# A change to a kernel

A Trainium2 kernel in raw Bass. Each change is traced through the code before it is run; then its result is given, and at the end why.

## The inputs

The reference program's inputs, by name, type and shape:

~~~text
x: float32 [4, 256, 256]
ctx_1024: float32 [4, 256, 128]
L0_xattn_in_proj_w: float32 [256, 128]
L0_xattn_conv_w: float32 [256, 4]
L0_xattn_conv_b: float32 [256]
L0_xattn_x_proj_w: float32 [40, 256]
L0_xattn_dt_proj_w: float32 [256, 8]
L0_xattn_dt_proj_b: float32 [256]
L0_xattn_A_log: float32 [256, 16]
L0_xattn_D: float32 [256]
L0_ffn_w_gate: float32 [1024, 256]
L0_ffn_w_up: float32 [1024, 256]
L0_ffn_w_down: float32 [256, 1024]
L1_xattn_in_proj_w: float32 [256, 128]
L1_xattn_conv_w: float32 [256, 1, 4]
L1_xattn_conv_b: float32 [256]
L1_xattn_x_proj_w: float32 [40, 256]
L1_xattn_dt_proj_w: float32 [256, 8]
L1_xattn_dt_proj_b: float32 [256]
L1_xattn_A_log: float32 [256, 16]
L1_xattn_D: float32 [256]
L1_ffn_gate_w: float32 [256, 8]
L1_ffn_w1: float32 [8, 256, 176]
L1_ffn_w3: float32 [8, 256, 176]
L1_ffn_w2: float32 [8, 176, 256]
~~~

## The kernel

This version passes the check below. Parts that the changes do not touch are left out, as marked.

~~~python
import numpy as np
import concourse.bass as bass
from concourse import mybir
from contextlib import ExitStack
P = 128
B, L, DX = 4, 256, 256
TOK = B * L
TT = L // P
DM, DI, DS, DR, DC = 128, 256, 16, 8, 4
HV = DI // P
NG, NM = 4, 4
GC = P // NG
W = NM * L
NPASS = 2 * B
BP = HV * NG
NBLK = NPASS * BP
NR = 8
KX = DX // P
HID = 1024
NE, EI = 8, 176
MOE = NE * EI
EPS = 1e-5
NPART = 3
PADW = DC - 1 + L
BIG = 1.0e18
ACT_FLOOR = -1e-15
UNITS = [(0, 0, 1), (0, 1, 1), (0, 2, 2), (1, 0, 2), (1, 2, 2)]
def pass_of(i):
    lay, b0, _ = UNITS[i]
    return lay * B + b0
def unit_of(p):
    return max(i for i in range(len(UNITS)) if pass_of(i) <= p)
def tiles_of(p):
    return HID // P if p < B else MOE // P
def groups_of(p):
    return (tiles_of(p) + 1) // 2
def group(p, j):
    return range(2 * j, min(2 * j + 2, tiles_of(p)))
def first_group(p):
    return sum(groups_of(i) for i in range(p))
HIDDEN_ON_POOL = ({1, 3}, {1, 3}, {1, 3}, {1, 3}, set(), set(), set(), set())
WEIGH_ON_POOL = {4, 5, 6}
def hidden_on_pool(p, j):
    return j in HIDDEN_ON_POOL[p]
def weigh_on_pool(p):
    return p in WEIGH_ON_POOL
CONV = ((-20, -20), (0, 1), (4, 6), (8, 10), (12, 14))
CONV_SILU = (-19, 2, 7, 11, 15)
PREP = dict(project_x=0, keep_x=1, project_dt=2, dt_abs=3, dt_exp=4, dt_ln=4, dt_more=4, lost=5, log=6, delta=7,
            delta_u=8)
PREP_AT = (-18, 3, 18, 50, 82)
GATE = dict(gate_stats=1, gate_aggr=2, gate_shift=2, gate_silu=5)
AFTER = dict(turn_y=3, add_y=4, ffn_stats=4, ffn_aggr=5, ffn_shift=5, ffn_norm=6, turn_x=7, keep_xt=7)
NET = 8
ROUTE = dict(route=9, top2=10, route_exp=11, route_w=12, turn_w=13, keep_w=14)
WEIGHT = 14
def schedule():
    at = {}
    def put(slot, *step):
        at.setdefault(slot, []).append(step)
    for i in range(len(UNITS)):
        for h in range(HV):
            put(CONV[i][h], "conv", i, h)
            put(CONV_SILU[i], "conv_silu", i, h)
        for name, off in PREP.items():
            put(PREP_AT[i] + off, name, i)
    for q in range(NPASS // 2):
        for name, off in GATE.items():
            put(32 * q + off, name, q)
    for p in range(NPASS):
        e = 16 * (p + 1)
        for name, off in AFTER.items():
            put(e + off, name, p)
        n, moe = groups_of(p), p >= B
        k = e + NET
        for j in range(n):
            put(k, "gate", p, j)
            put(k + 1, "tanh", p, j)
            put(k + 1, "silu", p, j)
            put(k + 1, "up", p, j)
            if hidden_on_pool(p, j):
                put(k + 2, "keep_up", p, j)
            put(k + 2, "hidden", p, j)
            if moe:
                r = max(e + WEIGHT + j, k + 2)
                put(r, "weight", p, j)
                if weigh_on_pool(p):
                    put(r + 1, "keep_weight", p, j)
                put(r + 1, "weigh", p, j)
            if (p, j) == (B - 1, n - 1):
                put(k + 1, "fetch", 0)
                put(k + 2, "fetch", 1)
            k += 2
        if moe:
            for name, off in ROUTE.items():
                put(e + off, name, p)
            k += 1
        for t in range(TT):
            put(k, "down", p, t)
            k += 2
        put(k, "add_down", p)
        if p == B - 1:
            put(k, "fetch", 2)
    return at
AT = schedule()
SLOTS = range(min(AT), max(AT) + 1)
READER = {"conv": "conv_silu", "project_x": "keep_x", "project_dt": "dt_more", "turn_y": "add_y", "turn_x": "keep_xt",
          "route": "top2", "turn_w": "keep_w", "gate": "silu", "up": "hidden", "weight": "weigh", "down": "add_down"}
def bank_uses():
    slot_of = {step: slot for slot, steps in AT.items() for step in steps}
    uses, ready, count = {}, [min(AT)] * 3, [0] * 7
    for slot in SLOTS:
        if slot == 2 * NBLK + 1:
            ready += [2 * NBLK - 1] * 4
        for kind, p, *at in AT.get(slot, []):
            if kind not in READER or (kind == "down" and at[0]):
                continue
            pair = kind == "project_dt"
            for i in range(2) if pair else at[:1] if kind != "down" else (None,):
                use = (kind, p) if i is None else (kind, p, i)
                reader = ("keep_weight" if kind == "weight" and weigh_on_pool(p) else
                          "keep_up" if kind == "up" and hidden_on_pool(p, at[0]) else READER[kind])
                b = ready.index(min(ready))
                uses[use] = (b, count[b])
                count[b] += 1
                ready[b] = slot_of[(reader, p) if pair or i is None else (reader,) + use[1:]]
            if not pair and kind != "down" and not at:
                use = (kind, p)
                b = ready.index(min(ready))
# ... lines 130 to 133 left out
USE = bank_uses()
def build(nc, x, ctx_t, in_proj_t, conv_w, channel, x_proj_t, dt_proj_t, a_log, w_gate_t, w_up_t, w_down_t,
          route_w, w1_t, w3_t, w2_t, sel_sum, ident, sel_weight, small, bc_rows, out):
    f32, bf16, u32 = mybir.dt.float32, mybir.dt.bfloat16, mybir.dt.uint32
    ALU, ACT = mybir.AluOpType, mybir.ActivationFunctionType
    ctx = ExitStack()
    with ctx:
        def sb(name, shape, dt=f32):
            return ctx.enter_context(nc.sbuf_tensor(name, shape, dt))
        def sem(name):
            return ctx.enter_context(nc.semaphore(name))
        xs = sb("xs", [P, TOK // P, DX])
        ctxt = sb("ctxt", [P, B, PADW])
        chan = sb("chan", [P, 2, HV, 3])
        xpr = sb("xpr", [P, 2, HV, DR + 2 * DS])
        dtp = sb("dtp", [DR, 2, HV, P])
# ... lines 150 to 166 left out
        xdbl = sb("xdbl", [DR + 2 * DS, 2 * L])
        mag = sb("mag", [P, HV, 2 * L])
        pos = sb("pos", [P, HV, 2 * L])
        val = sb("val", [P, 2, HV, 2 * L])
        spread = sb("spread", [P, HV, NG, 2, L])
        ring = sb("ring", [P, NR, NM, L])
# ... lines 173 to 201 left out
        hp = [ctx.enter_context(nc.psum_tensor(f"hp{i}", [P, NM, L], f32)) for i in range(2)]
        yps = ctx.enter_context(nc.psum_tensor("yps", [P, HV, L], f32))
        gen = [ctx.enter_context(nc.psum_tensor(f"gen{i}", [P, 2 * L], f32))[:] for i in range(3)]
# ... lines 205 to 207 left out
        in_taps1, in_ctx0, in_ctx1 = sem("in_taps1"), sem("in_ctx0"), sem("in_ctx1")
        in_w = [sem(f"in_{n}") for n in ("w1", "w3", "w2")]
        zeroed, wconv_made, a_exp, a_made, diag_made, selw_made = (sem(n) for n in (
            "zeroed", "wconv_made", "a_exp", "a_made", "diag_made", "selw_made"))
        bank_full = [sem(f"bank_full{i}") for i in range(7)]
        bank_read = [sem(f"bank_read{i}") for i in range(7)]
        mag_ready, exp_ready, ln_ready, more_ready = (sem(n) for n in (
            "mag_ready", "exp_ready", "ln_ready", "more_ready"))
        lost_ready, log_ready, delta_ready, du_ready = (sem(n) for n in (
            "lost_ready", "log_ready", "delta_ready", "du_ready"))
        bc_stored = sem("bc_stored")
        rep_in = [sem(f"rep_in{i}") for i in range(2)]
        spread_in = [[sem(f"spread_in{h}{g}") for g in range(NG)] for h in range(HV)]
        decayed, weighted, scanned, c_weighted, y_summed, y_gated = (sem(n) for n in (
            "decayed", "weighted", "scanned", "c_weighted", "y_summed", "y_gated"))
        half_set = sem("half_set")
        stats_made, aggregated, var_ready, rstd_ready, shift_ready = (
            [sem(f"{n}_{norm}") for norm in ("gate", "ffn")]
            for n in ("stats_made", "aggregated", "var_ready", "rstd_ready", "shift_ready"))
        gate_ready, ffn_normed, tanh_ready = (sem(n) for n in ("gate_ready", "ffn_normed", "tanh_ready"))
        routed, route_expd, weights_made = (sem(n) for n in ("routed", "route_expd", "weights_made"))
        weighed, pool_hidden, stored, dve_step = (sem(n) for n in ("weighed", "pool_hidden", "stored", "dve_step"))
        block = ctx.enter_context(nc.Block())
        def full(eng, use):
            b, n = USE[use]
            eng.wait_ge(bank_full[b], n + 1)
            return gen[b]
        def free(ins, use):
            ins.then_inc(bank_read[USE[use][0]], 1)
        def wait_read(eng, use):
            b, n = USE[use]
            eng.wait_ge(bank_read[b], n + 1)
        def block_of(k):
            p, r = divmod(k, BP)
            return (p, *divmod(r, NG))
        def group_use(n):
            p = max(i for i in range(NPASS) if first_group(i) <= n)
            return p, n - first_group(p)
        def pool_groups(p, j):
            before = sum(len(HIDDEN_ON_POOL[i]) for i in range(p))
            return before + sum(j is None or i <= j for i in HIDDEN_ON_POOL[p])
        def pool_weighed(p, j):
            return sum(groups_of(i) for i in sorted(WEIGH_ON_POOL) if i < p) + j + 1
        def wait_hidden(eng, p, j):
            if hidden_on_pool(p, j):
                eng.wait_ge(pool_hidden, pool_groups(p, j))
            else:
                wait_read(eng, ("up", p, j))
        def wait_final(eng, p, j):
            if p < B:
                wait_hidden(eng, p, j)
            elif weigh_on_pool(p):
                eng.wait_ge(weighed, pool_weighed(p, j))
            else:
                wait_read(eng, ("weight", p, j))
        def cols(i):
            _, b0, nb = UNITS[i]
            return slice(L * (b0 % 2), L * (b0 % 2) + L * nb)
        def ucols(i):
            _, b0, nb = UNITS[i]
            return slice(L * b0, L * (b0 + nb))
        def hidden_cols(p, j):
            return hid[:, p % 2, group(p, j)[0]:group(p, j)[-1] + 1, :]
        def wide(tile, p, j):
            return tile[:, 0:len(group(p, j)), :]
        def narrow(ps, p, j):
            return ps[:, 0:L * len(group(p, j))].rearrange("p (a n) -> p a n", n=L)
        def val_chain(eng, alu, i, stage):
            c, halves = cols(i), slice(0, HV)
            if stage == "lost":
                eng.wait_ge(more_ready, 2 * i + 1)
                if i == 0:
                    alu.scalar_tensor_tensor(out=val[:, 1, halves, c], in0=val[:, 1, halves, c], scalar=-1.0,
                                             in1=mag[:, halves, c], op0=ALU.add, op1=ALU.subtract)\
                        .then_inc(lost_ready, 1)
                else:
                    alu.tensor_tensor(val[:, 1, halves, c], val[:, 1, halves, c], mag[:, halves, c], ALU.add)\
                        .then_inc(lost_ready, 1)
            elif stage == "log":
                eng.wait_ge(ln_ready, i + 1)
                eng.wait_ge(lost_ready, i + 1)
                alu.tensor_tensor(val[:, 0, halves, c], val[:, 0, halves, c], val[:, 1, halves, c],
                                  ALU.add if i else ALU.subtract).then_inc(log_ready, 1)
            elif stage == "delta":
                eng.wait_ge(log_ready, i + 1)
                for h in range(HV):
                    wait_read(eng, ("project_dt", i, h))
                alu.tensor_tensor(val[:, 0, halves, c], val[:, 0, halves, c], pos[:, halves, c], ALU.add)\
                    .then_inc(delta_ready, 1)
            else:
                eng.wait_ge(delta_ready, i + 1)
                alu.tensor_tensor(val[:, 1, halves, c], val[:, 0, halves, c], u[:, UNITS[i][0], halves, ucols(i)],
                                  ALU.mult).then_inc(du_ready, 1)
                eng.wait_ge(du_ready, 2 * i + 1)
                nb = UNITS[i][2]
                alu.memset(val[:, 0, halves, c].rearrange("p h (b l) -> p h b l", b=nb)[:, :, :, 0:1], BIG)\
                    .then_inc(du_ready, 1)
        @block.sync
        def _(sync):
            sync.dma_start(taps[:, 0:HV], conv_w[0:1, 0:HV].to_broadcast([P, HV, DC, P])).then_inc(in_taps, 16)
            sync.dma_start(inp, in_proj_t).then_inc(in_proj, 16)
            sync.dma_start(ctxt[:, 0, DC - 1:], ctx_t[:, 0:L]).then_inc(in_ctx0, 16)
            sync.dma_start(xpr[:], x_proj_t).then_inc(in_par, 16)
            sync.dma_start(chan[:], channel).then_inc(in_par, 16)
            sync.dma_start(dtp[:], dt_proj_t).then_inc(in_par, 16)
            sync.dma_start(aneg[:], a_log).then_inc(in_par, 16)
            sync.dma_start(ctxt[:, 1:, DC - 1:], ctx_t[:, L:].rearrange("p (b l) -> p b l", b=B - 1))\
                .then_inc(in_ctx1, 16)
            sync.dma_start(taps[:, HV:], conv_w[0:1, HV:].to_broadcast([P, HV, DC, P])).then_inc(in_taps1, 16)
            sync.dma_start(idn[:], ident).then_inc(in_sel, 16)
            sync.dma_start(sely[:], sel_sum).then_inc(in_sel, 16)
            sync.dma_start(xs[:], x).then_inc(in_x, 16)
            sync.dma_start(selw32, sel_weight).then_inc(in_moe, 16)
            sync.dma_start(sml[:], small).then_inc(in_moe, 16)
            sync.dma_start(rw[:], route_w).then_inc(in_moe, 16)
            def store_bc(i):
                wait_read(sync, ("project_x", i))
                lay, _, nb = UNITS[i]
                sync.dma_start(bc_rows[lay, :, ucols(i)], xdbl[DR:, 0:L * nb]).then_inc(bc_stored, 16)
            def load_rep(p):
                lay, b = divmod(p, B)
                sync.wait_ge(bc_stored, 16 * (unit_of(p) + 1))
                if p >= 2:
                    sync.wait_ge(weighted, BP * (p - 1))
                    sync.wait_ge(c_weighted, BP * (p - 1))
                for i in range(NM):
                    src = bc_rows[lay, :, L * b:L * (b + 1)].rearrange("(q m i) l -> i q m l", q=2, i=NM)[i:i + 1]
                    sync.dma_start(bcrep[GC * i:GC * (i + 1), p % 2], src.to_broadcast([GC, 2, NM, L]))\
                        .then_inc(rep_in[p % 2], 16)
            def fill(p, h, g):
                b = p % B
                if p >= 1:
                    k = BP * (p - 1) + NG * h + g
                    sync.wait_ge(decayed, k + 1)
                    sync.wait_ge(weighted, k + 1)
                for i in range(NM):
                    sync.dma_start(spread[GC * i:GC * (i + 1), h, g],
                                   val[GC * g:GC * (g + 1), :, h, L * (b % 2):L * (b % 2 + 1)])\
                        .then_inc(spread_in[h][g], 16)
            for p in range(NPASS):
                if pass_of(unit_of(p)) == p:
                    store_bc(unit_of(p))
                load_rep(p)
                sync.wait_ge(du_ready, 2 * (unit_of(p) + 1))
                for h in range(HV):
                    for g in range(NG):
                        fill(p, h, g)
                if p == 0:
                    sync.dma_start(wg, w_gate_t).then_inc(in_ffn, 16)
                    sync.dma_start(wu, w_up_t).then_inc(in_ffn, 16)
                    sync.dma_start(wc[:, 0:HID // P, :], w_down_t).then_inc(in_ffn, 16)
            for p in range(B, NPASS):
                wait_read(sync, ("down", p))
# ... lines 361 to 364 left out
        def _(pe):
            def claim(use):
                b, n = USE[use]
                if n >= 1:
                    pe.wait_ge(bank_read[b], n)
                elif b >= 3:
                    pe.wait_ge(c_weighted, NBLK)
                return gen[b]
            def done(ins, use):
                ins.then_inc(bank_full[USE[use][0]], 1)
            def conv(i, h):
                lay, b0, nb = UNITS[i]
                pe.wait_ge(zeroed, 1)
                pe.wait_ge(in_ctx0, 16)
                if i >= 1:
                    pe.wait_ge(in_ctx1, 16)
                pe.wait_ge(wconv_made, lay * HV + h + 1)
                ps = claim(("conv", i, h))
                for k in range(DC):
                    last = nc.tensor.matmul(ps[:, 0:L * nb], wconv[:, lay * HV + h, k, :],
                                            ctxt[:, b0:b0 + nb, k:k + L], start=(k == 0), stop=(k == DC - 1))
                done(last, ("conv", i, h))
            def project_x(i):
                lay, _, nb = UNITS[i]
                for h in range(HV):
                    wait_read(pe, ("conv", i, h))
                pe.wait_ge(in_par, 64)
                ps = claim(("project_x", i))
                for h in range(HV):
                    last = nc.tensor.matmul(ps[0:DR + 2 * DS, 0:L * nb], xpr[:, lay, h, :], u[:, lay, h, ucols(i)],
                                            start=(h == 0), stop=(h == HV - 1))
                done(last, ("project_x", i))
            def project_dt(i):
                lay, _, nb = UNITS[i]
                wait_read(pe, ("project_x", i))
                for h in range(HV):
                    ps = claim(("project_dt", i, h))
                    done(nc.tensor.matmul(ps[:, 0:L * nb], dtp[:, lay, h, :], xdbl[0:DR, 0:L * nb],
                                          start=True, stop=True), ("project_dt", i, h))
            def sum_half(p, h):
                lay, b = divmod(p, B)
                n = 2 * p + h
                if n == 0:
                    pe.wait_ge(diag_made, 1)
                if n >= 1:
                    pe.wait_ge(y_gated, n)
                nc.tensor.matmul(yps[:, h, :], ddiag[:, lay * HV + h, :], u[:, lay, h, L * b:L * (b + 1)],
                                 start=True, stop=False, skip_group_check=True)
                pe.wait_ge(c_weighted, NG * (n + 1))
# ... lines 414 to 418 left out
            def turn_y(p):
                pe.wait_ge(y_gated, HV * (p + 1))
                ps = claim(("turn_y", p))
                for t in range(TT):
                    for h in range(HV):
                        last = nc.tensor.transpose(ps[:, t * DX + h * P:t * DX + (h + 1) * P],
                                                   sz[:, p % 2, h, t * P:(t + 1) * P], idn[:])
                done(last, ("turn_y", p))
            def turn_x(p):
                pe.wait_ge(ffn_normed, TT * (p + 1))
                ps = claim(("turn_x", p))
                for k in range(KX):
                    for t in range(TT):
                        last = nc.tensor.transpose(ps[:, k * L + t * P:k * L + (t + 1) * P],
                                                   xn[:, p % 2, t, k * P:(k + 1) * P], idn[:])
                done(last, ("turn_x", p))
            def route(p):
                wait_read(pe, ("turn_x", p))
                pe.wait_ge(in_moe, 48)
                ps = claim(("route", p))
                for t in range(TT):
                    for k in range(KX):
                        last = nc.tensor.matmul(ps[:, t * NE:(t + 1) * NE], xnt[:, p % 2, k, t * P:(t + 1) * P],
                                                rw[:, k, :], start=(k == 0), stop=(k == KX - 1))
                done(last, ("route", p))
            def turn_w(p):
                pe.wait_ge(weights_made, p - B + 1)
                ps = claim(("turn_w", p))
                for t in range(TT):
                    last = nc.tensor.transpose(ps[0:NPART * NE, t * P:(t + 1) * P],
                                               wprt[:, t].rearrange("p k e -> p (k e)"), idn[:])
                done(last, ("turn_w", p))
            def gate_or_up(p, j, which):
                if which == "gate" and j == 0:
                    wait_read(pe, ("turn_x", p))
                    if p == 0:
                        pe.wait_ge(in_ffn, 48)
                if p == B and j == 0:
                    pe.wait_ge(in_w[which == "up"], 16)
                w = ((wg, wu) if p < B else (w1, w3))[which == "up"]
                ps = claim((which, p, j))
                for a, t in enumerate(group(p, j)):
# ... lines 461 to 464 left out
            def weight(p, j):
                if j == 0:
                    pe.wait_ge(selw_made, 1)
                    wait_read(pe, ("turn_w", p))
                ps = claim(("weight", p, j))
                for a, t in enumerate(group(p, j)):
                    last = nc.tensor.matmul(ps[:, a * L:(a + 1) * L], selw[:, t * P:(t + 1) * P], wts[:],
                                            start=True, stop=True)
                done(last, ("weight", p, j))
            def down(p, t):
                if t == 0 and p == B:
                    pe.wait_ge(in_w[2], 16)
                ps = gen[USE[("down", p)][0]] if t else claim(("down", p))
                for j in range(groups_of(p)):
                    if t == 0:
                        wait_final(pe, p, j)
                    for k in group(p, j):
                        last = nc.tensor.matmul(ps[:, t * DX:(t + 1) * DX], hid[:, p % 2, k, t * P:(t + 1) * P],
                                                wc[:, k, :], start=(k == 0), stop=(k == tiles_of(p) - 1))
                if t == TT - 1:
                    done(last, ("down", p))
            for slot in SLOTS:
                n, r = divmod(slot - 9, 8)
                if r == 0 and 0 <= n < 2 * NPASS:
                    sum_half(*divmod(n, HV))
                for kind, p, *at in AT.get(slot, []):
                    if kind == "conv":
                        conv(p, *at)
                    elif kind == "project_x":
                        project_x(p)
                    elif kind == "project_dt":
                        project_dt(p)
                    elif kind == "turn_y":
                        turn_y(p)
                    elif kind == "turn_x":
                        turn_x(p)
                    elif kind == "route":
                        route(p)
                    elif kind == "turn_w":
                        turn_w(p)
                    elif kind == "gate" or kind == "up":
                        gate_or_up(p, at[0], kind)
                    elif kind == "weight":
                        weight(p, at[0])
                    elif kind == "down":
                        down(p, *at)
        @block.scalar
        def _(act):
            def conv_silu(i, h):
                ps = full(act, ("conv", i, h))
                lay, _, nb = UNITS[i]
                if i == 0 and h == 0:
                    act.wait_ge(in_par, 64)
                free(nc.scalar.activation(u[:, lay, h, ucols(i)], ps[:, 0:L * nb], ACT.Silu,
                                          bias=chan[:, lay, h, 0:1]), ("conv", i, h))
            def keep_x(i):
                if i >= 1:
                    act.wait_ge(bc_stored, 16 * i)
                ps = full(act, ("project_x", i))
                n = L * UNITS[i][2]
                free(nc.scalar.activation(xdbl[:, 0:n], ps[0:DR + 2 * DS, 0:n], ACT.Copy), ("project_x", i))
            def dt_abs(i):
                lay, _, nb = UNITS[i]
                if i >= 1:
                    act.wait_ge(lost_ready, i)
                for h in range(HV):
                    ps = full(act, ("project_dt", i, h))
                    nc.scalar.activation(mag[:, h, cols(i)], ps[:, 0:L * nb], ACT.Abs, bias=chan[:, lay, h, 1:2])\
                        .then_inc(mag_ready, 1)
            def dt_exp(i):
                act.wait_ge(mag_ready, HV * (i + 1))
                nc.scalar.activation(mag[:, :, cols(i)], mag[:, :, cols(i)], ACT.Exp, scale=-1.0).then_inc(exp_ready, 1)
            def dt_ln(i):
                act.wait_ge(exp_ready, i + 1)
                p = pass_of(i)
                for b in range(p, p + UNITS[i][2]):
                    if b >= 2:
                        for h in range(HV):
                            for g in range(NG):
                                act.wait_ge(spread_in[h][g], 16 * NM * (b - 1))
                nc.scalar.activation(val[:, 0, :, cols(i)], mag[:, :, cols(i)], ACT.Ln, bias=1.0).then_inc(ln_ready, 1)
            def dt_more(i):
                lay, _, nb = UNITS[i]
                nc.scalar.activation(val[:, 1, :, cols(i)], mag[:, :, cols(i)], ACT.Copy, bias=1.0)\
                    .then_inc(more_ready, 1)
                if i >= 1:
                    act.wait_ge(more_ready, 2 * i)
                    nc.scalar.activation(val[:, 1, :, cols(i)], val[:, 1, :, cols(i)], ACT.Copy, bias=1.0, scale=-1.0)\
                        .then_inc(more_ready, 1)
                    act.wait_ge(delta_ready, i)
                for h in range(HV):
                    ps = full(act, ("project_dt", i, h))
                    free(nc.scalar.activation(pos[:, h, cols(i)], ps[:, 0:L * nb], ACT.Relu, bias=chan[:, lay, h, 1:2]),
                         ("project_dt", i, h))
            def decay(k, part):
                p, h, g = block_of(k)
                if part == 0:
                    if k == 0:
                        act.wait_ge(a_made, 1)
                    if k >= 2:
                        act.wait_ge(c_weighted, k - 1)
                    act.wait_ge(spread_in[h][g], 16 * NM * (p + 1))
                for m in (2 * part, 2 * part + 1):
                    a = ((p // B * HV + h) * NG + g) * NM + m
                    ins = nc.scalar.activation(hp[k % 2][:, m, :], spread[:, h, g, 0, :], ACT.Exp, scale=aneg[:, a:a + 1])
                if part == 1:
                    ins.then_inc(decayed, 1)
            def fetch(i):
                w, to, use = ((w1_t, w1, ("gate", B - 1, groups_of(0) - 1)), (w3_t, w3, ("up", B - 1, groups_of(0) - 1)),
                              (w2_t, wc[:], ("down", B - 1)))[i]
                full(act, use)
                act.dma_start(to, w).then_inc(in_w[i], 16)
            def gate_silu(q):
                act.wait_ge(shift_ready[0], q + 1)
                if q >= 1:
                    full(act, ("turn_y", 2 * q - 1))
                for t in range(2 * TT):
                    a, h = divmod(t, HV)
                    nc.scalar.activation(sz[:, a, h, :], xs[:, 2 * TT * (q % 2) + t, :], ACT.Silu,
                                         bias=shift[0][:, t:t + 1], scale=rstd[0][:, t:t + 1]).then_inc(gate_ready, 1)
            def ffn_norm(p):
                act.wait_ge(shift_ready[1], p + 1)
                if p >= 2:
                    full(act, ("turn_x", p - 2))
                for t in range(TT):
                    nc.scalar.activation(xn[:, p % 2, t, :], xs[:, TT * (p % B) + t, :], ACT.Identity,
                                         bias=shift[1][:, t:t + 1], scale=rstd[1][:, t:t + 1]).then_inc(ffn_normed, 1)
            def keep_xt(p):
                if p >= 2:
                    full(act, ("up", p - 2, groups_of(p - 2) - 1))
                ps = full(act, ("turn_x", p))
                free(nc.scalar.activation(xnt[:, p % 2].rearrange("p k n -> p (k n)"), ps, ACT.Copy), ("turn_x", p))
            def tanh(p, j):
                n = first_group(p) + j
                ps = full(act, ("gate", p, j))
                if n >= 2:
                    wait_hidden(act, *group_use(n - 2))
                nc.scalar.activation(wide(th[:, n % 2], p, j), narrow(ps, p, j), ACT.Tanh, scale=0.5)\
                    .then_inc(tanh_ready, 1)
            def keep_up(p, j):
                i = pool_groups(p, j) - 1
                if i >= 2:
                    act.wait_ge(pool_hidden, i - 1)
                ps = full(act, ("up", p, j))
                free(nc.scalar.activation(wide(upc[:, i % 2], p, j), narrow(ps, p, j), ACT.Copy, scale=0.5), ("up", p, j))
            def keep_weight(p, j):
                n = pool_weighed(p, j) - 1
                if n >= 2:
                    act.wait_ge(weighed, n - 1)
                ps = full(act, ("weight", p, j))
                free(nc.scalar.activation(wide(wgt[:, n % 2], p, j), narrow(ps, p, j), ACT.Copy), ("weight", p, j))
            act.wait_ge(in_par, 64)
            nc.scalar.activation(aneg[:], aneg[:], ACT.Exp).then_inc(a_exp, 1)
            nc.scalar.preload_act_table_set("silu_and_others")
            for slot in SLOTS:
                k, part = divmod(slot + 2, 2)
                if 0 <= k < NBLK:
                    decay(k, part)
                for kind, p, *at in AT.get(slot, []):
                    if kind == "conv_silu":
                        conv_silu(p, *at)
                    elif kind == "keep_x":
                        keep_x(p)
                    elif kind == "dt_abs":
                        dt_abs(p)
                    elif kind == "dt_exp":
                        dt_exp(p)
                    elif kind == "dt_ln":
                        dt_ln(p)
                    elif kind == "dt_more":
                        dt_more(p)
                    elif kind == "fetch":
                        fetch(p)
                    elif kind == "gate_silu":
                        gate_silu(p)
                    elif kind == "ffn_norm":
                        ffn_norm(p)
                    elif kind == "keep_xt":
                        keep_xt(p)
                    elif kind == "keep_up":
                        keep_up(p, at[0])
                    elif kind == "keep_weight":
                        keep_weight(p, at[0])
                    elif kind == "tanh":
                        tanh(p, at[0])
                    elif kind == "route_exp":
                        act.wait_ge(routed, p - B + 1)
                        nc.scalar.activation(e21[:], d21[:], ACT.Exp).then_inc(route_expd, 1)
                    elif kind == "keep_w":
                        if p > B:
                            full(act, ("weight", p - 1, groups_of(p - 1) - 1))
                        ps = full(act, ("turn_w", p))
                        free(nc.scalar.activation(wts[:], ps[0:NPART * NE, 0:L], ACT.Copy), ("turn_w", p))
        @block.vector
        def _(dve):
            steps = [0]
            def then(ins):
                steps[0] += 1
                ins.then_inc(dve_step, 1)
                dve.wait_ge(dve_step, steps[0])
            def scan(k):
                p, h, g = block_of(k)
                dve.wait_ge(decayed, k + 1)
                dve.wait_ge(weighted, k + 1)
                tile = hp[k % 2][:].rearrange("p m l -> p (m l)")
                nc.vector.tensor_tensor_scan(tile, tile, ring[:, k % NR].rearrange("p m l -> p (m l)"), 0.0,
                                             ALU.mult, ALU.add).then_inc(scanned, 1)
            def times_c(k):
                p, h, g = block_of(k)
                dve.wait_ge(scanned, k + 1)
                nc.vector.tensor_tensor(ring[:, k % NR], hp[k % 2][:], bcrep[:, p % 2, 1], ALU.mult)\
                    .then_inc(c_weighted, 1)
            def gate_y(p, h):
                dve.wait_ge(y_summed, HV * p + h + 1)
                dve.wait_ge(gate_ready, 2 * TT * (p // 2 + 1))
                nc.vector.tensor_tensor(sz[:, p % 2, h, :], yps[:, h, :], sz[:, p % 2, h, :], ALU.mult)\
                    .then_inc(y_gated, 1)
            def stats(which, t0, n):
                for i in range(n):
                    nc.vector.bn_stats(bns[which][:, i, :], xs[:, t0 + i, :]).then_inc(stats_made[which], 1)
            def aggregate(which, n, times):
                for i in range(n):
                    dve.wait_ge(stats_made[which], n * times + i + 1)
                    nc.vector.bn_aggr(mv[which][:, i, :], bns[which][:, i, :]).then_inc(aggregated[which], 1)
                dve.wait_ge(aggregated[which], n * (times + 1))
                nc.vector.tensor_scalar(ve[which][:, 0:n], mv[which][:, 0:n, 1], EPS, None, ALU.add)\
                    .then_inc(var_ready[which], 1)
            def shifts(which, n, times):
                dve.wait_ge(rstd_ready[which], times + 1)
                nc.vector.scalar_tensor_tensor(out=shift[which][:, 0:n], in0=mv[which][:, 0:n, 0], scalar=-1.0,
                                               in1=rstd[which][:, 0:n], op0=ALU.mult, op1=ALU.mult)\
                    .then_inc(shift_ready[which], 1)
            def gate_stats(q):
                if q == 0:
                    dve.wait_ge(in_x, 16)
                else:
                    dve.wait_ge(gate_ready, 2 * TT * q)
                if q >= 2:
                    for p in range(2 * q - B, 2 * q - B + 2):
                        wait_read(dve, ("down", p))
                stats(0, 2 * TT * (q % 2), 2 * TT)
            def add_y(p):
                ps = full(dve, ("turn_y", p))
                rows = xs[:, TT * (p % B):TT * (p % B + 1), :].rearrange("p a b -> p (a b)")
                dve.wait_ge(gate_ready, 2 * TT * (p // 2 + 1))
                free(nc.vector.tensor_tensor(rows, ps, rows, ALU.add), ("turn_y", p))
            def ffn_stats(p):
                wait_read(dve, ("turn_y", p))
                if p >= 1:
                    dve.wait_ge(ffn_normed, TT * p)
                stats(1, TT * (p % B), TT)
            def silu(p, j):
                n = first_group(p) + j
                dve.wait_ge(tanh_ready, n + 1)
                ps = full(dve, ("gate", p, j))
                t = wide(th[:, n % 2], p, j)
                free(nc.vector.scalar_tensor_tensor(out=t, in0=t, scalar=1.0, in1=narrow(ps, p, j),
                                                    op0=ALU.add, op1=ALU.mult), ("gate", p, j))
            def hidden(p, j):
                n = first_group(p) + j
                if p >= 2 and j == 0:
                    full(dve, ("down", p - 2))
                wait_read(dve, ("gate", p, j))
                ps = full(dve, ("up", p, j))
                free(nc.vector.scalar_tensor_tensor(out=hidden_cols(p, j), in0=wide(th[:, n % 2], p, j), scalar=0.5,
                                                    in1=narrow(ps, p, j), op0=ALU.mult, op1=ALU.mult), ("up", p, j))
            def weigh(p, j):
                wait_hidden(dve, p, j)
                ps = full(dve, ("weight", p, j))
                free(nc.vector.tensor_tensor(hidden_cols(p, j), narrow(ps, p, j), hidden_cols(p, j), ALU.mult),
                     ("weight", p, j))
            def add_down(p):
                ps = full(dve, ("down", p))
                rows = xs[:, TT * (p % B):TT * (p % B + 1), :].rearrange("p a b -> p (a b)")
                dve.wait_ge(ffn_normed, TT * (p + 1))
                free(nc.vector.tensor_tensor(rows, ps, rows, ALU.add), ("down", p))
            def top2(p):
                ps = full(dve, ("route", p))
                ins = nc.vector.tensor_copy(lg[:].rearrange("p t e -> p (t e)"), ps[:, 0:TT * NE])
                free(ins, ("route", p))
                wait_read(dve, ("route", p))
                for t in range(TT):
                    ins = nc.vector.max(top[:, t, :], lg[:, t, :])
                then(ins)
                for t in range(TT):
# ... lines 750 to 752 left out
                if p > B:
                    dve.wait_ge(route_expd, p - B)
                nc.vector.tensor_tensor(d21[:], top[:, :, 1], top[:, :, 0], ALU.subtract).then_inc(routed, 1)
            def route_weights(p):
                dve.wait_ge(route_expd, p - B + 1)
                then(nc.vector.tensor_scalar(s21[:], e21[:], 1.0, None, ALU.add))
                then(nc.vector.reciprocal(p1[:], s21[:]))
                then(nc.vector.tensor_tensor(p2[:], e21[:], p1[:], ALU.mult))
# ... lines 761 to 764 left out
                then(ins)
                then(nc.vector.tensor_tensor(wtok[:], m1[:], m2[:], ALU.add))
                left = wtok[:]
                for k in range(NPART):
                    then(nc.vector.tensor_copy(whb[:, :, k, :], left))
                    if k < NPART - 1:
                        then(nc.vector.tensor_tensor(wr[:, :, k, :], left, whb[:, :, k, :], ALU.subtract))
                        left = wr[:, :, k, :]
                if p > B:
                    full(dve, ("turn_w", p - 1))
                nc.vector.tensor_copy(wprt[:], whb[:]).then_inc(weights_made, 1)
            def scale_taps(lay):
                dve.wait_ge((in_taps, in_taps1)[lay], 16)
                dve.wait_ge(in_proj, 16)
                for a in range(lay * HV, (lay + 1) * HV):
                    nc.vector.tensor_tensor(wconv[:, a], taps[:, a], inp[:, a, :].unsqueeze(1).to_broadcast([P, DC, P]),
                                            ALU.mult).then_inc(wconv_made, 1)
            def constants():
                dve.wait_ge(a_exp, 1)
                nc.vector.tensor_scalar(aneg[:], aneg[:], -1.0, ACT_FLOOR, ALU.mult, ALU.min).then_inc(a_made, 1)
                scale_taps(1)
                dve.wait_ge(in_sel, 32)
                dve.wait_ge(in_par, 64)
                for a in range(2 * HV):
                    ins = nc.vector.tensor_scalar(ddiag[:, a, :], idn[:], chan[:, a // HV, a % HV, 2:3], None, ALU.mult)
                ins.then_inc(diag_made, 1)
                dve.wait_ge(in_moe, 48)
                nc.vector.tensor_copy(selw[:], selw32).then_inc(selw_made, 1)
            nc.vector.memset(ctxt[:, :, 0:DC - 1], 0.0).then_inc(zeroed, 1)
            scale_taps(0)
            for slot in SLOTS:
                k, part = divmod(slot, 2)
                if 0 <= k < NBLK:
                    (times_c if part else scan)(k)
                if slot == -17:
                    constants()
                n, r = divmod(slot - 10, 8)
                if r == 0 and 0 <= n < 2 * NPASS:
                    gate_y(*divmod(n, HV))
                for kind, p, *at in AT.get(slot, []):
                    if kind in ("lost", "log", "delta", "delta_u") and p == 0:
                        val_chain(dve, nc.vector, p, kind)
                    elif kind == "gate_stats":
# ... lines 808 to 824 left out
                    elif kind == "silu":
                        silu(p, at[0])
                    elif kind == "hidden" and not hidden_on_pool(p, at[0]):
                        hidden(p, at[0])
                    elif kind == "weigh" and not weigh_on_pool(p):
                        weigh(p, at[0])
                    elif kind == "add_down":
                        add_down(p)
        @block.gpsimd
        def _(pool):
            def times_b(k):
                p, h, g = block_of(k)
                pool.wait_ge(spread_in[h][g], 16 * NM * (p + 1))
                if k % BP == 0:
                    pool.wait_ge(rep_in[p % 2], 16 * NM * (p // 2 + 1))
                if k == 0:
                    pool.wait_ge(selw_made, 1)
                if k >= NR:
                    pool.wait_ge(y_summed, (k - NR) // NG + 1)
                nc.gpsimd.tensor_tensor(ring[:, k % NR], spread[:, h, g, 1, :].unsqueeze(1).to_broadcast([P, NM, L]),
                                        bcrep[:, p % 2, 0], ALU.mult).then_inc(weighted, 1)
            def hidden(p, j):
                n = first_group(p) + j
                if p >= 2 and j == min(HIDDEN_ON_POOL[p]):
                    full(pool, ("down", p - 2))
                wait_read(pool, ("gate", p, j))
                wait_read(pool, ("up", p, j))
                nc.gpsimd.tensor_tensor(hidden_cols(p, j), wide(th[:, n % 2], p, j),
                                        wide(upc[:, (pool_groups(p, j) - 1) % 2], p, j), ALU.mult)\
                    .then_inc(pool_hidden, 1)
            def weigh(p, j):
                wait_hidden(pool, p, j)
                wait_read(pool, ("weight", p, j))
                nc.gpsimd.tensor_tensor(hidden_cols(p, j), wide(wgt[:, (pool_weighed(p, j) - 1) % 2], p, j),
                                        hidden_cols(p, j), ALU.mult).then_inc(weighed, 1)
            def power(which, n, times):
                pool.wait_ge(var_ready[which], times + 1)
                pool.wait_ge(half_set, 1)
                nc.gpsimd.tensor_tensor(rstd[which][:, 0:n], ve[which][:, 0:n], half[:, 0:n], ALU.pow)\
                    .then_inc(rstd_ready[which], 1)
            nc.gpsimd.memset(half[:], -0.5).then_inc(half_set, 1)
            for slot in SLOTS:
                k, part = divmod(slot + 4, 2)
                if part == 0 and 0 <= k < NBLK:
                    times_b(k)
                for kind, p, *at in AT.get(slot, []):
                    if kind in ("lost", "log", "delta", "delta_u") and p > 0:
                        val_chain(pool, nc.gpsimd, p, kind)
                    elif kind == "hidden" and hidden_on_pool(p, at[0]):
                        hidden(p, at[0])
                    elif kind == "weigh" and weigh_on_pool(p):
                        weigh(p, at[0])
                    elif kind == "gate_aggr":
# ... lines 878 to 880 left out
def kernel(**inputs):
# ... lines 882 to 887 left out
    def stacked(name, lay_out):
        return np.stack([lay_out(a[n + name]) for n in layers])
    def rows(w):
        return w.reshape(HV, P, -1).transpose(1, 0, 2)
    def k_tiles(w):
        return w.reshape(-1, P, w.shape[-1]).transpose(1, 0, 2)
    def by_block(w):
        w = w.reshape(HV, NG, GC, NM, NM)
        return w.transpose(4, 2, 0, 1, 3).reshape(P, HV * NG * NM)
# ... lines 897 to 918 left out
    arrays["small"] = np.tile(np.arange(NE, dtype=f), (P, 1))
    nc = bacc.Bacc("TRN2", target_bir_lowering=False, num_devices=1)
    arrays = {k: np.ascontiguousarray(v) for k, v in arrays.items()}
    args = [nc.dram_tensor(k, v.shape, mybir.dt.float32, kind="ExternalInput").ap() for k, v in arrays.items()]
    bc_rows = nc.dram_tensor("bc_rows", (2, 2 * DS, TOK), mybir.dt.float32, kind="Internal").ap()
    out = nc.dram_tensor("out", (P, TOK // P, DX), mybir.dt.float32, kind="ExternalOutput").ap()
# ... lines 925 to 928 left out
~~~

## The check

Each version is built for the chip and then run in the instruction-level simulator with its race detector on. The run must end, and the outputs must be finite and agree with the reference within bounds. A version can fail by a data race, a semaphore race, a deadlock, NaN or inf, wrong values, a read of memory that it has not written, or a refusal by the build. The simulator fills memory that was never written with NaN and refuses most reads of bytes that still belong to an earlier tile. The race detector takes semaphore waits and drains, with what follows from them, as order. Queue order serves between TensorE's matmuls and transposes, except in the row-tile case below; on another engine it does not order a compute instruction's write after an earlier compute instruction's read, whatever the distance. It also counts as data races, when nothing orders them, two engines on one PSUM bank and 32-partition quadrant, reads included; two matmuls from different row tiles of one tiling mode into one bank and quadrant; and two Pool instructions in which different Q7 cores both read or both write the same 16 partitions, the cores being counted from each operand's start partition. A wait on an engine's compute instruction covers its earlier compute instructions. Most reads of SBUF or PSUM bytes last written under another tensor's name are refused, padding included.

## Change 1, to the kernel above

~~~diff
--- before.py
+++ after.py
@@ -46,7 +46,7 @@
     return p in WEIGH_ON_POOL
 CONV = ((-20, -20), (0, 1), (4, 6), (8, 10), (12, 14))
 CONV_SILU = (-19, 2, 7, 11, 15)
-PREP = dict(project_x=0, keep_x=1, project_dt=2, dt_abs=3, dt_exp=4, dt_ln=4, dt_more=4, lost=5, log=6, delta=7,
+PREP = dict(project_x=0, keep_x=1, project_dt=2, dt_abs=3, dt_exp=4, dt_more=4, dt_ln=4, lost=5, log=6, delta=7,
             delta_u=8)
 PREP_AT = (-18, 3, 18, 50, 82)
 GATE = dict(gate_stats=1, gate_aggr=2, gate_shift=2, gate_silu=5)
@@ -275,19 +275,23 @@
         def val_chain(eng, alu, i, stage):
             c, halves = cols(i), slice(0, HV)
             if stage == "lost":
+                if i == 0:
+                    eng.wait_ge(exp_ready, 1)
+                    alu.tensor_scalar(val[:, 1, halves, c], mag[:, halves, c], 1.0, -1.0, ALU.add, ALU.add)\
+                        .then_inc(more_ready, 1)
+                    for h in range(HV):
+                        eng.wait_ge(mag_ready, h + 1)
+                        ps = full(eng, ("project_dt", 0, h))
+                        free(alu.tensor_scalar(pos[:, h, c], ps[:, 0:L], chan[:, 0, h, 1:2], 0.0, ALU.add, ALU.max),
+                             ("project_dt", 0, h))
                 eng.wait_ge(more_ready, 2 * i + 1)
-                if i == 0:
-                    alu.scalar_tensor_tensor(out=val[:, 1, halves, c], in0=val[:, 1, halves, c], scalar=-1.0,
-                                             in1=mag[:, halves, c], op0=ALU.add, op1=ALU.subtract)\
-                        .then_inc(lost_ready, 1)
-                else:
-                    alu.tensor_tensor(val[:, 1, halves, c], val[:, 1, halves, c], mag[:, halves, c], ALU.add)\
-                        .then_inc(lost_ready, 1)
+                alu.tensor_tensor(val[:, 1, halves, c], mag[:, halves, c], val[:, 1, halves, c],
+                                  ALU.add if i else ALU.subtract).then_inc(lost_ready, 1)
             elif stage == "log":
                 eng.wait_ge(ln_ready, i + 1)
                 eng.wait_ge(lost_ready, i + 1)
                 alu.tensor_tensor(val[:, 0, halves, c], val[:, 0, halves, c], val[:, 1, halves, c],
-                                  ALU.add if i else ALU.subtract).then_inc(log_ready, 1)
+                                  ALU.add).then_inc(log_ready, 1)
             elif stage == "delta":
                 eng.wait_ge(log_ready, i + 1)
                 for h in range(HV):
@@ -536,22 +540,22 @@
                 nc.scalar.activation(mag[:, :, cols(i)], mag[:, :, cols(i)], ACT.Exp, scale=-1.0).then_inc(exp_ready, 1)
             def dt_ln(i):
                 act.wait_ge(exp_ready, i + 1)
+                nc.scalar.activation(val[:, 0, :, cols(i)], mag[:, :, cols(i)], ACT.Ln, bias=1.0).then_inc(ln_ready, 1)
+            def dt_more(i):
+                lay, _, nb = UNITS[i]
+                act.wait_ge(exp_ready, i + 1)
                 p = pass_of(i)
                 for b in range(p, p + UNITS[i][2]):
                     if b >= 2:
                         for h in range(HV):
                             for g in range(NG):
                                 act.wait_ge(spread_in[h][g], 16 * NM * (b - 1))
-                nc.scalar.activation(val[:, 0, :, cols(i)], mag[:, :, cols(i)], ACT.Ln, bias=1.0).then_inc(ln_ready, 1)
-            def dt_more(i):
-                lay, _, nb = UNITS[i]
                 nc.scalar.activation(val[:, 1, :, cols(i)], mag[:, :, cols(i)], ACT.Copy, bias=1.0)\
                     .then_inc(more_ready, 1)
-                if i >= 1:
-                    act.wait_ge(more_ready, 2 * i)
-                    nc.scalar.activation(val[:, 1, :, cols(i)], val[:, 1, :, cols(i)], ACT.Copy, bias=1.0, scale=-1.0)\
-                        .then_inc(more_ready, 1)
-                    act.wait_ge(delta_ready, i)
+                act.wait_ge(more_ready, 2 * i)
+                nc.scalar.activation(val[:, 1, :, cols(i)], val[:, 1, :, cols(i)], ACT.Copy, bias=1.0, scale=-1.0)\
+                    .then_inc(more_ready, 1)
+                act.wait_ge(delta_ready, i)
                 for h in range(HV):
                     ps = full(act, ("project_dt", i, h))
                     free(nc.scalar.activation(pos[:, h, cols(i)], ps[:, 0:L * nb], ACT.Relu, bias=chan[:, lay, h, 1:2]),
@@ -631,7 +635,7 @@
                         dt_exp(p)
                     elif kind == "dt_ln":
                         dt_ln(p)
-                    elif kind == "dt_more":
+                    elif kind == "dt_more" and p > 0:
                         dt_more(p)
                     elif kind == "fetch":
                         fetch(p)
~~~

### Trace

1. Hunks in order.
 - `PREP`: `dt_more` is listed before `dt_ln`; both stay at offset 4.
 - `val_chain`, "lost", i == 0: the vector engine takes over the `val[:, 1]` write (`more_ready`), and the `pos` write from the `project_dt` banks (`bank_read`).
 - "lost", all i: one `tensor_tensor`, `mag` minus or plus `val[:, 1]`. "log": always ADD.
 - `dt_ln`: loses the `spread_in` waits. `dt_more`: gains an `exp_ready` wait and those `spread_in` waits; its `if i >= 1` falls away.
 - Scalar dispatch: `dt_more` runs only for p > 0.

2. Schedule order. `put(PREP_AT[i] + off, name, i)` runs in dict order, so slot -14 (i=0), 7, 22, 54 and 86 list `dt_more` before `dt_ln`. `bank_uses` takes `slot_of[("dt_more", 0)]` = -14 as ready time, while the real read moves to "lost" at -13. Does the bank choice go wrong? The printed part gives `conv(0,0)` bank 0, `conv(0,1)` bank 1, `project_x(0)` bank 2, `project_dt(0)` banks 0 and 1. `conv(1, ·)` follows at slots 0 and 1. Lines 130 to 133 are left out, but the ready time only picks a bank; safety comes from `pe.wait_ge(bank_read[b], n)` in `claim`, which waits for the vector engine's `free`. Slot 0 is later than -13 in any case.

3. Arithmetic. Write e for `mag`.
 - Unit 0 before: val1 = 1+e, lost = (val1 - 1) - e, log = ln - lost, which is ln + (e - ((1+e) - 1)).
 - Unit 0 now: val1 = (e+1) + (-1), lost = e - val1, log = ln + lost. The value is the same, with fp32 arithmetic in the vector engine.
 - Units 1 to 4: val1 = 1 - (1+e), lost = e + val1; only addition's operand order is swapped.
 - `pos` for unit 0: max(ps + bias, 0) replaces Relu with bias.
 The operands in `ALU.add if i else ALU.subtract` are now `mag` first, as the subtraction needs.

4. Operands of the added instructions. The first `tensor_scalar` reads SBUF `mag` [P, 2, 256] with two immediates. The second reads one PSUM tensor [P, 256], a [P, 1] fp32 `chan` pointer, an immediate, and writes SBUF fp32. `alu` is `nc.vector` there because Pool gets only `p > 0`; so no Pool instruction touches PSUM. `chan` is loaded: `constants()` at slot -17 holds `dve.wait_ge(in_par, 64)`, before -13 on the same queue.

5. Does the vector engine read a bank while ScalarE still reads it? `eng.wait_ge(mag_ready, h + 1)` follows `dt_abs(0)` for that h. `exp_ready` >= 1 already implies both, as `dt_exp` waits for `mag_ready` 2. The Trainium skill's PSUM page counts reads against reads as a collision, so this order matters, and it is present. PE's write is closed by `full`.

6. Vector engine's own hazards in "lost" of unit 0. val1 is written, `more_ready` becomes 1, and `eng.wait_ge(more_ready, 1)` stands before the subtraction. The skill's VectorE page says the drain does not make a same-engine read safe; the wait does. "delta" reads `pos` after `wait_read(eng, ("project_dt", 0, h))`, met by the new instructions' own increments. Closed.

7. `more_ready` counts. Unit 0: 1, from the vector engine. Unit 1: ScalarE raises it to 2, waits `2 * i` = 2, raises it to 3; Pool waits 3. Unit 2: 4, wait 4, 5, Pool waits 5. Unit 4: 8, then 9. Could ScalarE's first increment meet the vector engine's wait for 1? `dt_abs(1)` waits `lost_ready` >= 1, which comes after that wait, and `dt_more(1)` is behind it in ScalarE's queue. No.

8. Removed waits in `dt_ln`. It writes `val[:, 0]`, whose earlier bytes are read by the fill DMAs. Unit 0 and unit 1 (columns 0:256 and 256:512) are first uses. Unit 2, passes 2 and 3, needs `spread_in` at 64 and 128. Those waits now stand in `dt_more(2)`, issued immediately earlier on ScalarE, so `dt_ln(2)` is behind them. Units 3 and 4 take the same path. val1's own write is behind them as well.

9. WAR on `mag`. Formerly `dt_ln` preceded `dt_more`, so "lost", waiting on `more_ready`, covered its read of `mag`. Now `dt_ln(i)` is issued after both `more_ready` increments in units 1 to 4, and unit 0's only one comes from the vector engine. `dt_abs(i+1)` overwrites `mag` after `act.wait_ge(lost_ready, i)`, which no longer covers `dt_ln`. ScalarE's queue order does not order a write after an earlier read here. For unit 1 the columns differ. For unit 2, columns 0:512 overlap `dt_ln(1)`. Is there another path?
 `dt_abs(2)` first does `full(act, ("project_dt", 2, h))`. PE's `project_dt(2)` begins with `wait_read(pe, ("project_x", 2))`, released by `keep_x(2)` at slot 19. That is a ScalarE instruction issued after `dt_ln(1)` at slot 7, and a wait on it covers earlier ScalarE instructions. So the read of `dt_ln(1)`, and of `dt_ln(0)` at -14, is ordered by ScalarE to PE to ScalarE. Unit 3: `keep_x` at 51 after `dt_ln(2)` at 22. Unit 4: 83 after 54. The order is lost on one path and kept on this one.

10. Other WARs. `pos` of unit 2 is written after `delta_ready` >= 2, covering the vector engine's write and read. `mag` read by the new vector `tensor_scalar` precedes `lost_ready` 1. `val[:, 1]` from unit 0 is next written at unit 2, after the fills.

11. Deadlock. Unit 0: PE `project_dt` -16, ScalarE abs -15, exp and ln -14, vector "lost" -13, log -12, delta -11; nothing points back. Unit 1: `dt_more(1)` at slot 7 waits `delta_ready` 1 before `dt_ln(1)`; that comes from slot -11. Unit 2: `dt_more(2)` waits `delta_ready` 2, from Pool at slot 10, which needs `ln_ready` 2 from slot 7. The `spread_in` 128 wait keeps its old slot, 22. Pool's `lost(2)` needs only `more_ready` 5, raised before the delta wait. No cycle.

12. Shared counters. `log_ready` and `delta_ready` pass from the vector engine to Pool at unit 1. Pool's log(1) needs `ln_ready` 2, now behind `delta_ready` 1, so its increment cannot meet an earlier wait. `bank_read` increments stay one per use, and the next use is claimed only after them.

13. Forecast: no fault survives. The riskiest access is `dt_abs(i+1)` writing `mag` after `dt_ln(i)` read it, closed by `wait_read(pe, ("project_x", i))` in `project_dt`. A residue of doubt lies in the race detector's handling of that indirect path. A pass is expected.

Verdict before the run: it passes the check (chance of passing: 86 in 100).

### Result

The version passed the check. It also gave the right result on a Trainium2 chip.

## Why change 1 passed

A near version failed with a data race:

~~~text
RaceCondition: Single-core race (core 0)
WRITE(val) without proper synchronization with prior op READ(val) that updates spread_in11 to 128, but this WRITE only waited on spread_in11 >= 64. The prior op is SDMA packets on HWDGE queue of SP (qSPDynamicHW) engines 0,1,2,3,4,5,6,7,8,9,10,11,12,13,14,15 (#83 on engine 0).
Prior Instruction I-153 :  SP DMACopy out=[dt.float32@spread_set+395776:[[4096, 32], [256, 2], [1, 256]]] in=[dt.float32@val_set+66304:[[2048, 32], [1024, 2], [1, 256]]] queue=qSPDynamicHW mode=Copy oob_is_err=True cce_op=AluOpType.bypass single_packet=False ant_dge_precooked=False  update:S[spread_in11]+=16
[cut]
~~~

From that version to this one:

~~~diff
--- before.py
+++ after.py
@@ -541,4 +541,8 @@
             def dt_ln(i):
                 act.wait_ge(exp_ready, i + 1)
+                nc.scalar.activation(val[:, 0, :, cols(i)], mag[:, :, cols(i)], ACT.Ln, bias=1.0).then_inc(ln_ready, 1)
+            def dt_more(i):
+                lay, _, nb = UNITS[i]
+                act.wait_ge(exp_ready, i + 1)
                 p = pass_of(i)
                 for b in range(p, p + UNITS[i][2]):
@@ -547,8 +551,4 @@
                             for g in range(NG):
                                 act.wait_ge(spread_in[h][g], 16 * NM * (b - 1))
-                nc.scalar.activation(val[:, 0, :, cols(i)], mag[:, :, cols(i)], ACT.Ln, bias=1.0).then_inc(ln_ready, 1)
-            def dt_more(i):
-                lay, _, nb = UNITS[i]
-                act.wait_ge(exp_ready, i + 1)
                 nc.scalar.activation(val[:, 1, :, cols(i)], mag[:, :, cols(i)], ACT.Copy, bias=1.0)\
                     .then_inc(more_ready, 1)
~~~

The change moves `dt_more` ahead of `dt_ln` in `PREP`, so its write of `val[:, 1]` becomes ScalarE's first write of each reused `val` slice. Earlier fill DMAs still read that slice. What keeps it right is that `act.wait_ge(spread_in[h][g], 16 * NM * (b - 1))` moved with it, into `dt_more` before its first Copy. `dt_ln` follows on the same queue and is covered.

The near version left those waits in `dt_ln`, behind that write. Its message fits unit 2. The DMA reads `val` at 66304 = 32 × 2048 + 768, so g = 1, h = 1, second column half, and it brings `spread_in11` to 128: the fill of pass 1. At slot 22 ScalarE has issued `decay` up to k = 12 (pass 1, h = 1, g = 0). It has therefore waited on `spread_in11` only in k = 5, for 64, as the message says. The writer is not named; likely it is the first Copy of `dt_more(2)`, on columns 0:512.

The deciding rule comes from the message and the check: a compute instruction's write must be ordered after the earlier read of a DMA on SP's queue by a semaphore wait, here 128. Before the change `dt_ln`, holding the waits, came first.

The trace in hindsight. Step 8 decided it: it finds the waits in `dt_more(2)` ahead of both `val` writes, with 64 and 128 recounted correctly, and says "val1's own write is behind them as well". Steps 7, 9 and 11 also recount correctly. Step 2 partly rests on left-out lines of `bank_uses`, but closes on `claim` instead. The pass shows that the race detector found the `mag` overwrite of step 13 ordered, though not by which path, and the separate chip run gave the right result. Step 13 names the `mag` overwrite as riskiest, while the near version broke on `val`.

To carry over. When two writers of a reused buffer swap order on a queue, check that the waits for the buffer's old DMA readers stand before whichever write now comes first, and compare the counts the queue has already waited for.
